# A change to a kernel

A Trainium2 kernel in Tile for eight cores. Each change is traced through the code before it is run; then its result is given, and at the end why.

## The inputs

From the reference program:

~~~python
kernel_name = 'mk_seq_preln_d1_jaxref_r4_c894bc'
~~~

The reference program's inputs, by name, type and shape, before any split over the cores:

~~~text
L0_attn_x: bfloat16 [4, 2048, 256]
L0_attn_wq: bfloat16 [256, 256]
L0_attn_bq: bfloat16 [256]
L0_attn_wk: bfloat16 [256, 256]
L0_attn_bk: bfloat16 [256]
L0_attn_wv: bfloat16 [256, 256]
L0_attn_bv: bfloat16 [256]
L0_attn_wo: bfloat16 [256, 256]
L0_attn_bo: bfloat16 [256]
L0_ffn_Wg: bfloat16 [8, 256, 256]
L0_ffn_Wu: bfloat16 [8, 256, 256]
L0_ffn_Wd: bfloat16 [8, 256, 256]
L0_ffn_Wr: bfloat16 [256, 8]
L0_ffn_temperature: bfloat16 [1]
~~~

## The kernel

This version passes the check below. Parts that the changes do not touch are left out, as marked.

~~~python
from concourse import bass, mybir
F32 = mybir.dt.float32
BF16 = mybir.dt.bfloat16
I32 = mybir.dt.int32
ALU = mybir.AluOpType
ACTF = mybir.ActivationFunctionType
ENG = mybir.EngineType
GOLDEN_CENTER = 0.36787944117144233
GOLDEN_LOWER = 0.5 - 0.28768207245178085
GOLDEN_UPPER = 0.5
def input_shard_spec():
    return {"L0_attn_x": (("core_a", "core_b"), None, None)}
MANUAL = {ENG.PE, ENG.DVE, ENG.Activation, ENG.Pool}
class Kern:
    CHUNKS = ((0, 256), (256, 256), (512, 256), (768, 128), (896, 128))
    WARM = 10
    KEEP = 600
    SPILL = 5
    LAG = 2
    def __init__(self, tc, ins, outs):
# ... lines 21 to 27 stand in the diff
        x = ins["L0_attn_x"]
        g = nc.gpsimd
        self.pid = nc.partition_id()
        self.par = self.pid % 2
        def load(name, shape, src, eng=None):
            t = cp.tile(shape, BF16, name=name)
            (eng or nc.sync).dma_start(out=t[:], in_=src)
            return t
        w2 = lambda n: ins["L0_attn_" + n][:, :].rearrange("(k p) n -> p k n", p=128)
        row = lambda n: ins["L0_attn_" + n][:].rearrange("(o n) -> o n", o=1)
        xin = lambda c: x[0, 512 * c:512 * (c + 1), :].rearrange("(j p) d -> p j d", p=128)
        xs0 = cp.tile([128, 4, 256], BF16, name="x0")
        for h, e in ((0, nc.sync), (1, nc.scalar)):
            e.dma_start(out=xs0[:, 2 * h:2 * h + 2, :], in_=xin(0)[:, 2 * h:2 * h + 2, :])
        self.x_sb = [xs0]
        self.wraw, self.brow = {}, {}
        self.wraw["wk"] = load("wk", [128, 2, 256], w2("wk"), nc.scalar)
        self.wraw["wq"] = load("wq", [128, 2, 256], w2("wq"), nc.sync)
        self.brow["bk"] = load("bk", [1, 256], row("bk"))
        self.brow["bq"] = load("bq", [1, 256], row("bq"))
        self.wraw["wv"] = load("wv", [128, 2, 256], w2("wv"), nc.sync)
        self.bvb = load("bvb", [128, 256], ins["L0_attn_bv"][:].partition_broadcast(128))
        for c in (1, 2, 3):
            self.x_sb.append(load(f"x{c}", [128, 4, 256], xin(c)))
        self.bob = load("bob", [128, 256], ins["L0_attn_bo"][:].partition_broadcast(128))
        self.tb = load("tb", [128, 1], ins["L0_ffn_temperature"][:].partition_broadcast(128))
        self.xo = cp.tile([128, 8, 256], BF16, name="xo")
        for i in range(8):
            nc.sync.dma_start(out=self.xo[:, i, :], in_=x[0, bass.ds(self.par + 256 * i, 128, step=2), :])
        self.wo = load("wo", [128, 2, 256], w2("wo"))
        self.wr = load("wr", [128, 2, 8], ins["L0_ffn_Wr"][:, :].rearrange("(k p) n -> p k n", p=128))
        self.wg = cp.tile([128, 8, 2, 256], BF16, name="wg")
        self.wu = cp.tile([128, 8, 2, 256], BF16, name="wu")
        self.wd = cp.tile([128, 8, 2, 256], BF16, name="wd")
        for e2 in range(4):
            for t, n in ((self.wg, "Wg"), (self.wu, "Wu"), (self.wd, "Wd")):
                nc.sync.dma_start(out=t[:, 2 * e2:2 * e2 + 2, :, :],
                                  in_=ins["L0_ffn_" + n][2 * e2:2 * e2 + 2, :, :].rearrange("e (k p) n -> p e k n", p=128))
        self.ident = cp.tile([128, 128], BF16, name="ident")
        g.memset(self.ident[:], 1.0)
        g.affine_select(out=self.ident[:], in_=self.ident[:], compare_op=ALU.is_equal, fill=0.0,
                        base=0, pattern=[[-1, 128]], channel_multiplier=1)
        self.mhalf = cp.tile([128, 4], F32, name="mhalf")
        g.memset(self.mhalf[:], -0.5)
        one = cp.tile([1, 1], BF16, name="one")
        nc.vector.memset(one[:], 1.0)
        act = cp.tile([1, 1], F32, name="act")
        nc.scalar.activation(out=act[:], in_=one[:], func=ACTF.Exp)
        self.wpad, self.bias = {}, {}
        brow = {}
        for n in ("wk", "wq"):
            w = cp.tile([128, 2, 16, 32], BF16, name=n + "p")
            (nc.vector if n == "wk" else g).memset(w[:].bitcast(I32), 0)
            self.wpad[n] = w
        for n in ("bk", "bq"):
            b = cp.tile([1, 16, 32], BF16, name=n + "p")
            g.memset(b[:].bitcast(I32), 0)
            brow[n] = b
        for n in ("wk", "wq"):
            nc.scalar.copy(self.wpad[n][:, :, :, 0:16], self.wraw[n][:].rearrange("p k (h i) -> p k h i", i=16))
        pt = self.ps.tile([128, 512], F32, name="pbias", tag="gu")
        for m, n in enumerate(("bk", "bq")):
            nc.scalar.copy(brow[n][:, :, 0:16], self.brow[n][:].rearrange("p (h i) -> p h i", i=16))
            bf = brow[n][:].rearrange("p h i -> p (h i)")
            for q in range(4):
                nc.tensor.matmul(pt[:, 4 * m + q:4 * m + q + 1], bf[:, 128 * q:128 * (q + 1)], one[:], start=True, stop=True)
            for k in range(2):
                nc.tensor.matmul(pt[:, 8 + 2 * m + k:9 + 2 * m + k], self.brow[n][:, 128 * k:128 * (k + 1)], one[:], start=True, stop=True)
        bs = cp.tile([128, 12], F32, name="bs")
        nc.scalar.copy(bs[:], pt[:, 0:12])
        self.bias = {"bk": bs[:, 0:4], "bq": bs[:, 4:8], "uk": bs[:, 8:10], "uq": bs[:, 10:12]}
    def init_v(self, c):
        g = self.nc.gpsimd
        g.memset(self.V[c][:].bitcast(I32), 0)
        g.memset(self.V[c][:, :, :, 16:17], 1.0)
    def init_kq(self, c):
        for q in range(4):
            self.nc.gpsimd.memset(self.QT[q][c][:].bitcast(I32), 0)
            self.nc.gpsimd.memset(self.KT[q][c][:].bitcast(I32), 0)
    def setup_mask(self):
        nc, cp = self.nc, self.const
# ... lines 109 to 115 left out
        g.tensor_copy(parf[:], two[:, bass.ds(nc.gpsimd.partition_id() % 2, 1)])
        itf = cp.tile([128, 64], F32, name="itf")
        g.tensor_copy(itf[:], it[:])
        self.mask = cp.tile([128, 2, 2, 64], BF16, name="mask")
        for a in range(2):
            for b in range(2):
                g.tensor_scalar(out=self.mask[:, a, b, :], in0=itf[:], scalar1=parf[:, 0:1], scalar2=0.0, op0=ALU.add, op1=ALU.is_ge)
    def bias_xo(self, i):
        self.nc.gpsimd.tensor_add(self.xo[:, i, :], self.xo[:, i, :], self.bob[:])
    def setup3(self):
        nc, cp = self.nc, self.const
        tf = cp.tile([128, 1], F32, name="tf")
        tb = self.tb
        nc.vector.tensor_copy(tf[:], tb[:])
        self.tinv = cp.tile([128, 1], F32, name="tinv")
        nc.vector.reciprocal(self.tinv[:], tf[:])
        nc.vector.tensor_scalar(out=self.tinv[:], in0=self.tinv[:], scalar1=0.5, scalar2=None, op0=ALU.mult)
    def ln_stats(self, src, n, name):
        nc, wp = self.nc, self.small
        st = wp.tile([128, n, 6], F32, name=name + "st")
        mv = wp.tile([128, n, 2], F32, name=name + "mv")
        for j in range(n):
            nc.vector.bn_stats(out=st[:, j, :], in_=src(j))
        for j in range(n):
            nc.vector.bn_aggr(out=mv[:, j, :], in_=st[:, j, :])
        v = wp.tile([128, n], F32, name=name + "v")
        nc.gpsimd.tensor_scalar(out=v[:], in0=mv[:, :, 1], scalar1=1.0, scalar2=1e-5, op0=ALU.mult, op1=ALU.add)
        r = wp.tile([128, n], F32, name=name + "r")
        nc.gpsimd.tensor_tensor(out=r[:], in0=v[:], in1=self.mhalf[:, 0:n], op=ALU.pow)
        return mv, r
    def mm(self, out, lhsT, rhs, start, stop, **kw):
        m = lhsT.shape[-1]
        for r in range(0, m, 32):
            self.nc.tensor.matmul(out[r:r + 32], lhsT[:, r:r + 32], rhs, start=start, stop=stop, **kw)
        self.cols += rhs.free_size()
    def tr(self, out, in_):
        for r in range(0, in_.shape[-1], 32):
            self.nc.tensor.transpose(out[r:r + 32], in_[:, r:r + 32], self.ident[:])
        self.cols += 128
    def ln_apply(self, src, dst, mv, r, n):
        for j in range(n):
            self.nc.vector.tensor_scalar(out=dst[:, j, :], in0=src(j), scalar1=mv[:, j, 0:1], scalar2=r[:, j:j + 1],
                                         op0=ALU.subtract, op1=ALU.mult)
    def proj0(self):
        nc = self.nc
        z = self.zero = self.const.tile([128, 512], BF16, name="zero")
        nc.vector.memset(z[:].bitcast(I32), 0)
        w = self.psd.tile([128, 2, 256], F32, name="pd")
        for _ in range(self.WARM):
            self.mm(w[:].rearrange("p a b -> p (a b)"), self.ident[:], z[:], True, True)
        x = self.x_sb[0]
        xn = self.work.tile([128, 4, 256], BF16, name="xn")
        st = [self.ln_stats(lambda j: x[:, 2 * h + j, :], 2, "l1") for h in range(2)]
        pts = [self.ps.tile([128, 2, 256], BF16, name="ptr", tag="gu") for h in range(2)]
        for h in range(2):
            mv, r = st[h]
            self.ln_apply(lambda j: x[:, 2 * h + j, :], xn[:, 2 * h:2 * h + 2], mv, r, 2)
            for t in range(2):
                for k in range(2):
                    self.tr(pts[h][:, k, 128 * t:128 * (t + 1)], xn[:, 2 * h + t, 128 * k:128 * (k + 1)])
        nc.scalar.copy(self.xnT[0][:, :, 0:256], pts[0][:])
        nc.vector.tensor_copy(self.xnT[0][:, :, 256:512], pts[1][:])
        wk = self.wpad["wk"][:].rearrange("p k h i -> p k (h i)")
        wq = self.wpad["wq"][:].rearrange("p k h i -> p k (h i)")
        def kq_k(g, eng):
            pk = self.ps.tile([128, 512], F32, name="pk", tag="gu")
            for k in range(2):
                self.mm(pk, wk[:, k, 128 * g:128 * (g + 1)], self.xnT[0][:, k, :], k == 0, k == 1)
            if eng is nc.scalar:
                nc.scalar.activation(out=self.KT[g][0][:], in_=pk[:], func=ACTF.Identity, bias=self.bias["bk"][:, g:g + 1], scale=1.0)
            else:
                nc.vector.tensor_scalar(out=self.KT[g][0][:], in0=pk[:], scalar1=self.bias["bk"][:, g:g + 1], scalar2=None, op0=ALU.add)
        def kq_q(g):
            pq = self.ps.tile([128, 256], F32, name="pq", tag="gu")
            for k in range(2):
                nc.tensor.matmul(pq[:], wq[:, k, 128 * g:128 * (g + 1)], self.xnT[0][:, k, bass.ds(self.par, 256, step=2)], start=(k == 0), stop=(k == 1))
            nc.vector.tensor_scalar(out=self.QT[g][0][:], in0=pq[:], scalar1=self.bias["bq"][:, g:g + 1], scalar2=None, op0=ALU.add)
        kq_k(0, nc.scalar)
        kq_q(0)
        V = self.v_pieces(0)
        return [lambda: kq_k(1, nc.vector), lambda: kq_q(1), V[0], V[1],
                lambda: kq_k(2, nc.vector), lambda: kq_q(2), lambda: kq_k(3, nc.vector), lambda: kq_q(3)]
    def v_pieces(self, c):
        nc = self.nc
        def p_v(h):
            def f():
                pv = self.ps.tile([128, 2, 256], F32, name="pv", tag="gu")
                for jj in range(2):
                    j = 2 * h + jj
                    for k in range(2):
                        self.mm(pv[:, jj, :], self.xnT[c][:, k, 128 * j:128 * (j + 1)], self.wraw["wv"][:, k, :], k == 0, k == 1)
                nc.vector.tensor_tensor(out=self.V[c][:, 2 * h:2 * h + 2, :, 0:16], in0=pv[:].rearrange("p j (h i) -> p j h i", i=16),
# ... lines 208 to 227 stand in the diff
                    self.tr(pt[:, k, 128 * j:128 * (j + 1)], xn[:, j, 128 * k:128 * (k + 1)])
            nc.vector.tensor_copy(self.xnT[c][:], pt[:])
        def spread(dst, src, h):
            for g in range(2):
                for r in range(4):
                    nc.sync.dma_start(out=dst[2 * h + g][c][32 * r:32 * r + 16, :], in_=src[64 * g + 16 * r:64 * g + 16 * r + 16, :])
        def p_k(h):
            def f():
                pk = self.ps.tile([128, 512], F32, name="pk", tag="gu")
                for k in range(2):
                    self.mm(pk, self.wraw["wk"][:, k, 128 * h:128 * (h + 1)], self.xnT[c][:, k, :], k == 0, k == 1)
                ku = self.work.tile([128, 512], BF16, name="ku")
                nc.vector.tensor_scalar(out=ku[:], in0=pk[:], scalar1=self.bias["uk"][:, h:h + 1], scalar2=None, op0=ALU.add)
                spread(self.KT, ku, h)
            return f
        def p_q(h):
            def f():
                pq = self.ps.tile([128, 256], F32, name="pq", tag="gu")
                for k in range(2):
                    nc.tensor.matmul(pq[:], self.wraw["wq"][:, k, 128 * h:128 * (h + 1)], self.xnT[c][:, k, bass.ds(self.par, 256, step=2)], start=(k == 0), stop=(k == 1))
                qu = self.work.tile([128, 256], BF16, name="qu")
# ... lines 249 to 255 stand in the diff
            res = [([(d, 0, 256), (d + 1, 64, 0), (d + 3, 192, 192)], 512, ((0, 1), (192, 2))), ([(d + 2, 128, 0)], 128, ((0, 1),))]
        else:
            extra = [(j, 0, 192 + n * i) for i, j in enumerate(range(d - d % 4, d))]
            res = [([(d, 0, 64), (d + 1, 64, 0)] + extra, 192 + n * len(extra), ((0, 2),))]
            d -= d % 4
        m = 512 // n
        for j in range(0, d, m):
            res.append(([(j + i, 0, n * i) for i in range(m)], 512, ()))
        return res
    def later(self, n, f):
        self.due.append([n, f])
    def run_due(self):
        for d in self.due:
            d[0] -= 1
        now = [f for n, f in self.due if n <= 0]
        self.due = [d for d in self.due if d[0] > 0]
        for f in now:
            f()
    def attn(self):
        nc = self.nc
        seq = []
        for c, (q0, nq) in enumerate(self.CHUNKS):
            for g in range(4):
                ps = self.pairs(q0, nq)
                done = 0
                tot = sum(len(p[0]) for p in ps)
                for n, (blks, w, masks) in enumerate(ps):
                    seq.append(dict(c=c, g=g, blks=blks, w=w, masks=masks, first=done, tot=tot, last=(n == len(ps) - 1), start=(n == 0), P={}))
                    done += len(blks)
        N = len(seq)
        left = {c: sum(1 for s in seq if s["c"] == c) for c in range(len(self.CHUNKS))}
# ... lines 287 to 299 stand in the diff
                    O = self.pso.tile([128, 512], F32, name="O")
                self.av(a, O)
                if a["last"]:
                    nq = self.CHUNKS[a["c"]][1]
                    ob = self.osb.tile([128, 256], BF16, name="Osb")
                    nc.vector.tensor_copy(ob[:, 0:nq], O[:, 0:nq])
# ... lines 306 to 333 stand in the diff
        q0, nq = self.CHUNKS[s["c"]]
        qt, qs = q0 // 256, q0 % 256
        S = self.pss.tile([128, 2, 512], F32, name="S")
        P = self.pp.tile([128, 2, 512], BF16, name="P")
        for (j, qo, col) in s["blks"]:
            for b in range(2):
# ... lines 340 to 350 stand in the diff
        nq = self.CHUNKS[s["c"]][1]
        for i, (j, qo, col) in enumerate(s["blks"]):
            for r in range(4):
                nc.tensor.matmul(O[32 * r:32 * r + 32, qo:nq], self.V[j // 4][:, j % 4, 4 * g + r, :], s["P"][r // 2][:, r % 2, col:col + nq - qo],
                                 start=(s["first"] + i == 0), stop=(s["first"] + i == s["tot"] - 1))
    def post(self, c, Osb):
        nc = self.nc
        q0, nq = self.CHUNKS[c]
        T = nq // 128
        st = {}
        def p1():
            for t in range(T):
                self.bias_xo(q0 // 128 + t)
            pt = self.ps.tile([128, 2, 16, 32], BF16, name="pot", tag="gu")
            for t in range(T):
                for g in range(4):
                    self.tr(pt[:, t, 4 * g:4 * g + 4, :].rearrange("p h i -> p (h i)"), Osb[g][:, 128 * t:128 * (t + 1)])
            rc = self.small.tile([128, 2, 16, 1], F32, name="rc")
            nc.vector.reciprocal(rc[:, 0:T], pt[:, 0:T, :, 16:17])
            on = self.work.tile([128, 2, 16, 16], BF16, name="on")
            for t in range(T):
                nc.vector.tensor_tensor(out=on[:, t], in0=pt[:, t, :, 0:16], in1=rc[:, t].to_broadcast([128, 16, 16]), op=ALU.mult)
            st["on"] = on
            self.later(1, p2)
        def p2():
            pt = self.ps.tile([128, 2, 256], BF16, name="pat", tag="gu")
            on = st["on"][:].rearrange("p t h i -> p t (h i)")
            for k in range(2):
                for t in range(T):
                    self.tr(pt[:, k, 128 * t:128 * (t + 1)], on[:, t, 128 * k:128 * (k + 1)])
            at = self.work.tile([128, 2, 256], BF16, name="at")
            nc.vector.tensor_copy(at[:, :, 0:nq], pt[:, :, 0:nq])
            st["at"] = at
            self.later(1, p3)
        def p3():
            px = self.ps.tile([128, 2, 256], F32, name="px", tag="gu")
            at = st["at"]
            for t in range(T):
                for k in range(2):
                    self.mm(px[:, t, :], at[:, k, 128 * t:128 * (t + 1)], self.wo[:, k, :], k == 0, k == 1)
            x1 = self.x1p.tile([128, 2, 256], F32, name="x1")
            i0 = q0 // 128
# ... lines 393 to 402 stand in the diff
                for t in range(T):
                    self.tr(pt[:, k, 128 * t:128 * (t + 1)], st["xn"][:, t, 128 * k:128 * (k + 1)])
            xt = self.x1p.tile([128, 2, 256], BF16, name="xt2")
            nc.vector.tensor_copy(xt[:, :, 0:nq], pt[:, :, 0:nq])
            st["xt"] = xt
            self.later(1, p5)
        def p5():
            pl = self.ps.tile([128, 2, 8], F32, name="pl", tag="gu")
# ... lines 411 to 419 stand in the diff
            wt = self.work.tile([16, 128], BF16, name="wt")
            nc.vector.tensor_copy(wt[0:8 * T], pw[0:8 * T])
            dr = self.dram.tile([16, 128], BF16, name=f"wdr{c}")
            nc.sync.dma_start(out=dr[0:8 * T], in_=wt[0:8 * T])
# ... lines 424 to 481 stand in the diff
                for i in range(2):
# ... lines 483 to 521 stand in the diff
                    y = self.work.tile([128, 2, 256], BF16, name="y")
# ... lines 523 to 550 stand in the diff
            cc.wait_inc(sem, inc, acquire=[rv[:]])
        o = self.out[:, 2 * q0:2 * (q0 + nq), :].rearrange("b (t p two) d -> two p b t d", two=2, p=128)
        for par in range(2):
            for b in range(4):
                nc.sync.dma_start(out=o[par, :, b], in_=rv[:, 2 * b + par, :].rearrange("p (t d) -> p t d", t=T))
    def run(self):
        tc = self.tc
        with (
            tc.sbuf_pool(name="const", bufs=1) as self.const,
            tc.sbuf_pool(name="work", bufs=2) as self.work,
# ... lines 561 to 567 stand in the diff
            tc.psum_pool(name="ps", bufs=2) as self.ps,
            tc.psum_pool(name="psd", bufs=1) as self.psd,
            tc.psum_pool(name="pso", bufs=1) as self.pso,
            tc.psum_pool(name="pss", bufs=2) as self.pss,
        ):
            with tc.manual_schedule(engines=MANUAL):
                cp = self.const
                self.xnT = [cp.tile([128, 2, 512], BF16, name=f"xnT{c}") for c in range(4)]
                self.KT = [[cp.tile([128, 512], BF16, name=f"KT{g}_{c}") for c in range(4)] for g in range(4)]
                self.QT = [[cp.tile([128, 256], BF16, name=f"QT{g}_{c}") for c in range(4)] for g in range(4)]
                self.V = [cp.tile([128, 4, 16, 32], BF16, name=f"V{c}") for c in range(4)]
# ... lines 579 to 589 stand in the diff
~~~

## The check

Each version is built for the chip and then run in the instruction-level simulator with its race detector on. The run must end, and the outputs must be finite and agree with the reference within bounds. A version can fail by a data race, a semaphore race, a deadlock, NaN or inf, wrong values, a read of memory that it has not written, or a refusal by the build. The simulator fills memory that was never written with NaN and refuses most reads of bytes that still belong to an earlier tile. Tile gives a tile its slot at its first write; tiles of one tag take their slots in the order in which the code first writes them, while other ready work may be reordered; a deadlock over slots is found when the kernel is built.

## Change 1, to the kernel above

~~~diff
--- before.py
+++ after.py
@@ -21,7 +21,8 @@
         self.tc, self.nc = tc, tc.nc
         self.ins, self.out = ins, outs[0]
         self.qa, self.qb, self.due = [], [], []
-        self.cols = 0
+        self.cols, self.gu = 0, 0
+        self.late, self.tiny, self.qd, self.scalers, self.downs = [], [], [], [], 0
     def setup(self):
         nc, tc, ins = self.nc, self.tc, self.ins
         cp = self.const
@@ -208,20 +209,19 @@
                                         in1=self.bvb[:].rearrange("p (o h i) -> p o h i", o=1, i=16).to_broadcast([128, 2, 16, 16]), op=ALU.add)
             return f
         return [p_v(0), p_v(1)]
-    def proj_pieces(self, c):
-        nc = self.nc
+    def ln_pieces(self, c):
+        x = self.x_sb[c]
         st = {}
-        x = self.x_sb[c]
         def p_st():
-            self.init_v(c)
-            self.init_kq(c)
             st["mv"], st["r"] = self.ln_stats(lambda j: x[:, j, :], 4, "l1")
         def p_ln():
-            xn = self.work.tile([128, 4, 256], BF16, name="xn")
-            self.ln_apply(lambda j: x[:, j, :], xn, st["mv"], st["r"], 4)
-            st["xn"] = xn
+            self.xn[c] = self.work.tile([128, 4, 256], BF16, name="xn")
+            self.ln_apply(lambda j: x[:, j, :], self.xn[c], st["mv"], st["r"], 4)
+        return p_st, p_ln
+    def proj_pieces(self, c):
+        nc = self.nc
         def p_tr():
-            xn = st["xn"]
+            xn = self.xn[c]
             pt = self.ps.tile([128, 2, 512], BF16, name="ptr", tag="gu")
             for j in range(4):
                 for k in range(2):
@@ -249,7 +249,7 @@
                 nc.vector.tensor_scalar(out=qu[:], in0=pq[:], scalar1=self.bias["uq"][:, h:h + 1], scalar2=None, op0=ALU.add)
                 spread(self.QT, qu, h)
             return f
-        return [p_st, p_ln, p_tr, p_k(0), p_q(0), p_k(1), p_q(1)] + self.v_pieces(c)
+        return [p_tr, p_k(0), p_q(0), p_k(1), p_q(1)] + self.v_pieces(c)
     def pairs(self, q0, n):
         d = q0 // 64
         if n == 256:
@@ -287,13 +287,28 @@
         O = None
         self.Osb = {}
         credit = 0.0
-        self.qk(seq[0], 0)
+        c0 = -1
+        self.qk(seq[0], 0)()
         for n in range(N + self.LAG):
             if n < N:
-                self.qk(seq[n], 1)
-            if n + 1 < N:
-                self.qk(seq[n + 1], 0)
-            self.cols = 0
+                self.qk(seq[n], 1)()
+            self.pop_tiny(2)
+            ex = self.qk(seq[n + 1], 0) if n + 1 < N else None
+            self.cols = self.gu = 0
+            if n < N:
+                c = seq[n]["c"]
+                rem = left[c]
+                if c != c0:
+                    c0 = c
+                    self.start_chunk(c)
+                todo = len(self.qa) + self.downs
+                credit = min(2.0, credit + todo / (rem + (self.SPILL if n + rem < N else 0))) if todo else 0.0
+                if self.qa:
+                    if credit >= 1 and self.qa[0][0]:
+                        self.qa.pop(0)[1]()
+                        credit -= 1
+            if ex:
+                ex()
             if n >= self.LAG:
                 a = seq[n - self.LAG]
                 if a["start"]:
@@ -306,28 +321,62 @@
                     self.Osb[a["g"]] = ob
                     if a["g"] == 3:
                         self.post(a["c"], dict(self.Osb))
+            self.pop_tiny(2)
             if n < N:
-                c = seq[n]["c"]
-                rem = left[c]
                 self.run_due()
                 for _ in range(-(-len(self.qb) // rem)):
                     self.qb.pop(0)()
-                if self.qa:
-                    credit += len(self.qa) / (rem + (self.SPILL if n + rem < N else 0))
-                    while credit >= 1 and self.qa:
-                        self.qa.pop(0)()
-                        credit -= 1
+                    self.pop_tiny(1)
+                while credit >= 1:
+                    if self.qa and not self.qa[0][0]:
+                        self.qa.pop(0)[1]()
+                    elif self.qd:
+                        self.qd.pop(0)()
+                        self.downs -= 1
+                    else:
+                        break
+                    credit -= 1
+                self.run_scale()
                 left[c] -= 1
-                if left[c] == 0 and self.proj:
-                    self.qb += self.proj.pop(0)
                 if n >= self.LAG and not a["last"]:
                     while self.cols < self.KEEP:
                         self.mm(O[:, 256:512], self.ident[:], self.zero[:, 0:256], False, False, skip_group_check=True)
-        self.tail = True
-        while self.due or self.qb or self.qa:
+            self.flush_late()
+        self.tail, self.fin = True, None
+        while not self.fin or self.downs:
             self.run_due()
             if self.qa:
-                self.qa.pop(0)()
+                self.qa.pop(0)[1]()
+            if self.qd:
+                self.qd.pop(0)()
+                self.downs -= 1
+            self.run_scale()
+            self.flush_late()
+            if not self.fin:
+                self.pop_tiny(99)
+        self.fin()
+        while self.due:
+            self.run_due()
+    def run_scale(self):
+        if self.scalers and self.scalers[0]():
+            self.scalers.pop(0)
+    def pop_tiny(self, k):
+        for _ in range(k):
+            if self.tiny:
+                self.tiny.pop(0)()
+    def flush_late(self):
+        while self.late:
+            self.late.pop(0)()
+            self.pop_tiny(1)
+    def start_chunk(self, c):
+        if c < 3:
+            self.qb += self.proj_pieces(c + 1)
+        if c < 2:
+            self.init_v(c + 2)
+            self.init_kq(c + 2)
+            a, b = self.ln_pieces(c + 2)
+            self.later(3, a)
+            self.later(5, b)
     def qk(self, s, u):
         nc = self.nc
         g, w = s["g"], s["w"]
@@ -340,11 +389,13 @@
                 r = 2 * u + b
                 nc.tensor.matmul(S[:, b, col:col + nq - qo], self.KT[g][j // 4][32 * r:32 * r + 32, 128 * (j % 4):128 * (j % 4 + 1)],
                                  self.QT[g][qt][32 * r:32 * r + 32, qs + qo:qs + nq], start=True, stop=True)
-        nc.scalar.activation(out=P[:, :, 0:w], in_=S[:, :, 0:w], func=ACTF.Exp, scale=0.25)
-        for col, m in s["masks"]:
-            v = P[:, :, col:col + 64 * m]
-            nc.gpsimd.tensor_mul(v, v, self.mask[:, :, 0:m, :].rearrange("p a b t -> p a (b t)"))
         s["P"][u] = P
+        def ex():
+            nc.scalar.activation(out=P[:, :, 0:w], in_=S[:, :, 0:w], func=ACTF.Exp, scale=0.25)
+            for col, m in s["masks"]:
+                v = P[:, :, col:col + 64 * m]
+                nc.gpsimd.tensor_mul(v, v, self.mask[:, :, 0:m, :].rearrange("p a b t -> p a (b t)"))
+        return ex
     def av(self, s, O):
         nc = self.nc
         g = s["g"]
@@ -393,10 +444,13 @@
             nc.vector.tensor_tensor(out=x1[:, 0:T], in0=px[:, 0:T], in1=self.xo[:, i0:i0 + T, :], op=ALU.add)
             st["x1"] = x1
             st["mv"], st["r"] = self.ln_stats(lambda t: x1[:, t, :], T, "l2")
+            self.later(1, p3b)
+        def p3b():
+            x1 = st["x1"]
             xn = self.work.tile([128, 2, 256], BF16, name="xn2")
             self.ln_apply(lambda t: x1[:, t, :], xn, st["mv"], st["r"], T)
             st["xn"] = xn
-            self.later(2, p4)
+            self.later(1, p4)
         def p4():
             pt = self.ps.tile([128, 2, 256], BF16, name="pxt", tag="gu")
             for k in range(2):
@@ -411,9 +465,12 @@
             for t in range(T):
                 for k in range(2):
                     self.mm(pl[:, t, :], st["xt"][:, k, 128 * t:128 * (t + 1)], self.wr[:, k, :], k == 0, k == 1)
-            st["W"] = self.route(pl, T)
-            self.ffn_pieces(c, st)
-            self.later(3, p6)
+            if c == len(self.CHUNKS) - 1:
+                self.route(pl, T, st, None)
+                self.fin = lambda: self.last_ffn(c, st)
+            else:
+                self.route(pl, T, st, lambda: self.later(1, p6))
+                self.ffn_pieces(c, st)
         def p6():
             pw = self.ps.tile([16, 128], BF16, name="pw", tag="gu")
             nc.tensor.transpose(pw[0:8 * T], st["W"][:, :, 0:T].rearrange("p e t -> p (e t)"), self.ident[:])
@@ -424,58 +481,54 @@
             wb = self.wbp.tile([128, 8, 256], BF16, name="wb")
             nc.sync.dma_start(out=wb[:, :, 0:nq], in_=dr[0:8 * T].rearrange("a q -> (a q)").partition_broadcast(128).rearrange("p (e q) -> p e q", e=8))
             st["wb"] = wb
+            self.later(2, lambda: st.update(ready=True))
         self.later(1, p1)
-    def route(self, pl, N):
+    def route(self, pl, N, st, done):
         nc, sp = self.nc, self.small
         v = nc.vector
         T = lambda n, k=8: sp.tile([128, N, k], F32, name=f"{n}{N}")
-        th, inh, z, ds, w, fb = (T(n) for n in ("th", "inh", "zone", "dist", "rw", "fb"))
+        th, z, d, ds, w, fb, m8, rp, fw, u = (T(n) for n in ("th", "zone", "d", "dist", "rw", "fb", "m8", "rep", "fw", "u"))
+        ws, no, rs = (T(n, 1) for n in ("ws", "no", "rs"))
+        last = done is None
+        W = st["W"] = sp.tile([128, 8, N], F32 if last else BF16, name=f"W{N}{last}")
         nc.scalar.activation(out=th[:], in_=pl[:, 0:N, :], func=ACTF.Tanh, scale=self.tinv[:, 0:1])
-        v.tensor_scalar(out=inh[:], in0=th[:], scalar1=0.5, scalar2=0.5, op0=ALU.mult, op1=ALU.add)
-        v.tensor_scalar(out=z[:], in0=inh[:], scalar1=GOLDEN_LOWER, scalar2=None, op0=ALU.is_ge)
-        v.scalar_tensor_tensor(out=z[:], in0=inh[:], scalar=GOLDEN_UPPER, in1=z[:], op0=ALU.is_le, op1=ALU.mult)
-        v.tensor_scalar(out=inh[:], in0=inh[:], scalar1=-GOLDEN_CENTER, scalar2=None, op0=ALU.add)
-        v.scalar_tensor_tensor(out=ds[:], in0=inh[:], scalar=-1.0, in1=inh[:], op0=ALU.mult, op1=ALU.max)
-        W = sp.tile([128, 8, N], BF16, name=f"W{N}")
-        def rest():
+        q = self.tiny.append
+        def exps():
             nc.scalar.activation(out=w[:], in_=ds[:], func=ACTF.Exp, scale=-10.0)
             nc.scalar.activation(out=fb[:], in_=ds[:], func=ACTF.Exp, scale=-1.0 / 0.3)
-            v.tensor_mul(w[:], w[:], z[:])
-            ws, no = T("ws", 1), T("no", 1)
-            v.tensor_reduce(out=ws[:], in_=w[:], axis=mybir.AxisListType.X, op=ALU.add)
-            v.tensor_scalar(out=no[:], in0=ws[:], scalar1=1e-8, scalar2=None, op0=ALU.is_lt)
-            m8, rep = T("m8"), T("rep")
+        def start():
+            q(lambda: v.tensor_scalar(out=d[:], in0=th[:], scalar1=0.5, scalar2=0.5 - GOLDEN_CENTER, op0=ALU.mult, op1=ALU.add))
+            q(lambda: v.scalar_tensor_tensor(out=ds[:], in0=d[:], scalar=-1.0, in1=d[:], op0=ALU.mult, op1=ALU.max))
+            q(lambda: v.tensor_scalar(out=z[:], in0=th[:], scalar1=2 * GOLDEN_LOWER - 1, scalar2=None, op0=ALU.is_ge))
+            q(lambda: v.scalar_tensor_tensor(out=z[:], in0=th[:], scalar=2 * GOLDEN_UPPER - 1, in1=z[:], op0=ALU.is_le, op1=ALU.mult))
+            q(lambda: self.later(1, lambda: (exps(), self.later(1, rest))))
+        def rest():
+            q(lambda: v.tensor_mul(w[:], w[:], z[:]))
             for t in range(N):
-                v.max(out=m8[:, t, :], in_=fb[:, t, :])
-            v.memset(m8[:, :, 2:8], 2.0)
+                q(lambda t=t: v.max(out=m8[:, t, :], in_=fb[:, t, :]))
+            q(lambda: v.tensor_reduce(out=ws[:], in_=w[:], axis=mybir.AxisListType.X, op=ALU.add))
+            q(lambda: v.memset(m8[:, :, 2:8], 2.0))
+            q(lambda: v.tensor_scalar(out=no[:], in0=ws[:], scalar1=1e-8, scalar2=None, op0=ALU.is_lt))
             for t in range(N):
-                v.match_replace(out=rep[:, t, :], in_to_replace=m8[:, t, :], in_values=fb[:, t, :], imm_value=0.0)
-            fw = T("fw")
-            v.tensor_sub(fw[:], fb[:], rep[:])
-            fs = T("fs", 1)
-            v.tensor_reduce(out=fs[:], in_=fw[:], axis=mybir.AxisListType.X, op=ALU.add)
-            v.tensor_scalar(out=fs[:], in0=fs[:], scalar1=1e-8, scalar2=None, op0=ALU.max)
-            v.reciprocal(fs[:], fs[:])
-            v.tensor_mul(fs[:], fs[:], no[:])
-            v.tensor_mul(fw[:], fw[:], fs[:].to_broadcast([128, N, 8]))
-            keep = T("keep", 1)
-            v.tensor_scalar(out=keep[:], in0=no[:], scalar1=-1.0, scalar2=1.0, op0=ALU.mult, op1=ALU.add)
-            v.tensor_mul(w[:], w[:], keep[:].to_broadcast([128, N, 8]))
-            v.tensor_add(w[:], w[:], fw[:])
-            v.tensor_reduce(out=ws[:], in_=w[:], axis=mybir.AxisListType.X, op=ALU.add)
-            v.tensor_scalar(out=ws[:], in0=ws[:], scalar1=1e-8, scalar2=None, op0=ALU.max)
-            v.reciprocal(ws[:], ws[:])
-            v.tensor_scalar(out=ws[:], in0=ws[:], scalar1=0.5, scalar2=None, op0=ALU.mult)
-            v.tensor_mul(W[:].rearrange("p e t -> p t e"), w[:], ws[:].to_broadcast([128, N, 8]))
-        self.later(1, rest)
-        return W
+                q(lambda t=t: v.match_replace(out=rp[:, t, :], in_to_replace=m8[:, t, :], in_values=fb[:, t, :], imm_value=0.0))
+            q(lambda: v.tensor_sub(fw[:], fb[:], rp[:]))
+            for t in range(N):
+                q(lambda t=t: v.scalar_tensor_tensor(out=u[:, t, :], in0=fw[:, t, :], scalar=no[:, t, :], in1=w[:, t, :], op0=ALU.mult, op1=ALU.add))
+            q(lambda: v.tensor_reduce(out=rs[:], in_=u[:], axis=mybir.AxisListType.X, op=ALU.add))
+            q(lambda: v.tensor_scalar(out=rs[:], in0=rs[:], scalar1=1e-8, scalar2=None, op0=ALU.max))
+            q(lambda: v.reciprocal(rs[:], rs[:]))
+            for t in range(N):
+                q(lambda t=t: v.tensor_scalar(out=W[:, :, t], in0=u[:, t, :], scalar1=rs[:, t, :], scalar2=0.5, op0=ALU.mult, op1=ALU.mult))
+            if done:
+                q(done)
+        self.later(1, start)
     def ffn_pieces(self, c, st):
         nc = self.nc
         q0, nq = self.CHUNKS[c]
         T = nq // 128
         ne = 256 // nq
         U = 8 // ne
-        H, A = {}, {}
+        H, A, HW = {}, {}, {}
         D = {}
         def mm(ps, w, u):
             for e in range(ne):
@@ -483,39 +536,48 @@
                     for k in range(2):
                         self.mm(ps[:, e, i, :], w[:, ne * u + e, k, 128 * i:128 * (i + 1)], st["xt"][:, k, 0:nq], k == 0, k == 1)
         shape = [128, ne, 2, nq]
+        def ps(name):
+            if self.tail:
+                t = self.pss.tile([128, 2, 512], F32, name="S")
+                return t[:, 0, :].rearrange("p (e i q) -> p e i q", e=ne, i=2)
+            return self.ps.tile(shape, F32, name=name, tag="gu")[:]
         def gate(u):
             def f():
-                pg = self.ps.tile(shape, F32, name="pg", tag="gu")
+                pg = ps("pg")
                 mm(pg, self.wg, u)
                 t = self.work.tile(shape, BF16, name="tanh", tag="tanh")
-                nc.scalar.activation(out=t[:], in_=pg[:], func=ACTF.Tanh, scale=0.5)
-                a = self.work.tile(shape, BF16, name="sil", tag="sil")
-                nc.vector.scalar_tensor_tensor(out=a[:], in0=t[:], scalar=1.0, in1=pg[:], op0=ALU.add, op1=ALU.mult)
-                A[u] = a
+                nc.scalar.activation(out=t[:], in_=pg, func=ACTF.Tanh, scale=0.5)
+                def fin():
+                    a = self.work.tile(shape, BF16, name="sil", tag="sil")
+                    nc.vector.scalar_tensor_tensor(out=a[:], in0=t[:], scalar=1.0, in1=pg, op0=ALU.add, op1=ALU.mult)
+                    A[u] = a
+                self.late.append(fin)
             return f
         def up(u):
             def f():
-                pu = self.ps.tile(shape, F32, name="pu", tag="gu")
+                pu = ps("pu")
                 mm(pu, self.wu, u)
-                h = self.hp.tile(shape, BF16, name="h", tag="h")
-                nc.vector.tensor_tensor(out=h[:], in0=pu[:], in1=A.pop(u)[:], op=ALU.mult)
-                H[u] = h
+                def fin():
+                    h = self.hp.tile(shape, BF16, name="h", tag="h")
+                    nc.vector.tensor_tensor(out=h[:], in0=pu, in1=A.pop(u)[:], op=ALU.mult)
+                    H[u] = h
+                self.late.append(fin)
             return f
         def scale(u):
             hw = self.hp.tile(shape, BF16, name="hw", tag="hw")
             w = st["wb"][:, ne * u:ne * (u + 1), 0:nq].rearrange("p e (o q) -> p e o q", o=1).to_broadcast(shape)
             nc.gpsimd.tensor_tensor(out=hw[:], in0=H[u][:], in1=w, op=ALU.mult)
-            H[u] = hw
+            HW[u] = hw
         def down(u):
             def f():
                 if u == 0:
                     D["d"] = self.psd.tile([128, 2, 256], F32, name="pd")
                 d = D["d"]
-                n, N = 0, ne * T * 2
+                n = 0
                 for e in range(ne):
                     for t in range(T):
                         for i in range(2):
-                            self.mm(d[:, t, :], H[u][:, e, i, 128 * t:128 * (t + 1)], self.wd[:, ne * u + e, i, :],
+                            self.mm(d[:, t, :], HW[u][:, e, i, 128 * t:128 * (t + 1)], self.wd[:, ne * u + e, i, :],
                                     u == 0 and n == 0, u == U - 1 and e == ne - 1 and i == 1, skip_group_check=True)
                             n += 1
                 if u == U - 1:
@@ -523,28 +585,67 @@
                     nc.vector.tensor_tensor(out=y[:, 0:T], in0=d[:, 0:T], in1=st["x1"][:, 0:T], op=ALU.add)
                     self.later(1, lambda: self.send(c, y))
             return f
-        def scaled(f, u):
-            def g():
-                if u >= 0:
-                    scale(u)
-                f()
-            return g
-        LAG = 3
-        for u in range(U + LAG):
-            if u < U:
-                self.qa.append(gate(u))
-                self.qa.append(scaled(up(u), u - LAG + 1))
-            else:
-                uu = u - LAG + 1
-                if uu < U:
-                    self.qa.append(lambda uu=uu: scale(uu))
-            if u >= LAG:
-                self.qa.append(down(u - LAG))
+        def next_scale():
+            u = D.setdefault("u", 0)
+            if u < U and st.get("ready") and u in H:
+                scale(u)
+                D["u"] += 1
+                self.qd.append(down(u))
+            return D["u"] == U
+        for u in range(U):
+            self.qa.append((True, gate(u)))
+            self.qa.append((False, up(u)))
+        self.scalers.append(next_scale)
+        self.downs += U
+    def last_ffn(self, c, st):
+        nc = self.nc
+        q0, nq = self.CHUNKS[c]
+        assert nq == 128
+        shape = [128, 2, 2, 128]
+        d = [self.pss.tile([128, 2, 512], F32, name="S") for _ in range(2)]
+        H = {}
+        def gu(u):
+            p = []
+            for w in (self.wg, self.wu):
+                t = self.ps.tile(shape, F32, name="pg", tag="gu")
+                for e in range(2):
+                    for i in range(2):
+                        for k in range(2):
+                            self.mm(t[:, e, i, :], w[:, 2 * u + e, k, 128 * i:128 * (i + 1)], st["xt"][:, k, 0:128], k == 0, k == 1)
+                p.append(t)
+            t = self.work.tile(shape, BF16, name="tanh", tag="tanh")
+            nc.scalar.activation(out=t[:], in_=p[0][:], func=ACTF.Tanh, scale=0.5)
+            a = self.work.tile(shape, BF16, name="sil", tag="sil")
+            nc.vector.scalar_tensor_tensor(out=a[:], in0=t[:], scalar=1.0, in1=p[0][:], op0=ALU.add, op1=ALU.mult)
+            h = H[u] = self.hp.tile(shape, BF16, name="h", tag="h")
+            nc.vector.tensor_tensor(out=h[:], in0=p[1][:], in1=a[:], op=ALU.mult)
+        def dn(u):
+            for e in range(2):
+                for i in range(2):
+                    self.mm(d[u // 2][:, u % 2, 256 * e:256 * (e + 1)], H[u][:, e, i, :], self.wd[:, 2 * u + e, i, :], i == 0, i == 1)
+        for u in range(5):
+            if u < 4:
+                gu(u)
+                self.pop_tiny(6)
+            if u:
+                dn(u - 1)
+            self.run_due()
+        while self.due or self.tiny:
+            self.run_due()
+            self.pop_tiny(99)
+        acc = st["x1"][:, 0, :]
+        y = self.work.tile([128, 2, 256], BF16, name="y")
+        wf = st["W"]
+        for e in range(8):
+            src = d[e // 4][:, (e // 2) % 2, 256 * (e % 2):256 * (e % 2) + 256]
+            out = y[:, 0, :] if e == 7 else acc
+            nc.vector.scalar_tensor_tensor(out=out, in0=src, scalar=wf[:, e, 0:1], in1=acc, op0=ALU.mult, op1=ALU.add)
+        self.send(c, y)
     def send(self, c, y):
         nc, tc = self.nc, self.tc
         q0, nq = self.CHUNKS[c]
         T = nq // 128
-        rv = self.const.tile([128, 8, 256 * T], BF16, name=f"rv{c}")
+        rv = self.rvp.tile([128, 8, 256 * T], BF16, name=f"rv{T}")
         with tc.collective(replica_groups=[list(range(8))], shared_outs=[rv[:]], sems=1) as cc:
             (sem,) = cc.sems
             inc = cc.remote_dma_broadcast_einops(rv[:], y[:, 0:T].rearrange("p t d -> p (t d)"), remote_sem=sem, repeat="R p f -> S p R f")
@@ -561,7 +662,8 @@
             tc.sbuf_pool(name="small", bufs=2) as self.small,
             tc.sbuf_pool(name="x1p", bufs=3) as self.x1p,
             tc.sbuf_pool(name="wbp", bufs=2) as self.wbp,
-            tc.sbuf_pool(name="hp", bufs=6) as self.hp,
+            tc.sbuf_pool(name="rvp", bufs=2) as self.rvp,
+            tc.sbuf_pool(name="hp", bufs=9) as self.hp,
             tc.sbuf_pool(name="osb", bufs=8) as self.osb,
             tc.sbuf_pool(name="pp", bufs=8) as self.pp,
             tc.tile_pool(name="dram", bufs=1, space=bass.MemoryType.DRAM) as self.dram,
@@ -579,11 +681,16 @@
                 self.tail = False
                 self.setup()
                 p0 = self.proj0()
+                self.xn = {}
                 self.init_v(0)
                 self.setup_mask()
+                st, ln = self.ln_pieces(1)
+                st()
+                self.later(2, ln)
+                self.init_v(1)
+                self.init_kq(1)
                 self.setup3()
-                self.qb += p0 + self.proj_pieces(1)
-                self.proj = [self.proj_pieces(2), self.proj_pieces(3)]
+                self.qb += p0
                 self.attn()
 def kernel(tc, ins, outs):
     Kern(tc, ins, outs).run()
~~~

### Trace

1. The hunks, in order.
 - `__init__`: new lists `late, tiny, qd, scalers`, counters `downs, gu`.
 - `ln_pieces` split from `proj_pieces`; `self.xn[c]`, tag xn, 2 slots.
 - `attn`: gate pieces before the delayed exp, DVE tails in `late`, routing ops in `tiny`, down pieces in `qd`; new tail loop; `start_chunk`.
 - `qk` returns `ex`; P is written there.
 - `p3b` inserted; `p5` splits off the last chunk.
 - `route`: new algebra, one DVE op per closure.
 - `ffn_pieces`: h and hw separate, `next_scale`; in the tail PSUM tag S.
 - `last_ffn`: down sums in both S tiles, weights applied afterwards.
 - `send`: rv from `rvp`, 2 slots; hp 6 to 9.
 - `run`: LN of chunk 1 queued before `attn`.

2. Does every projection still precede its reader? `pairs` gives 2, 4, 6, 4, 4 entries per g, so chunks start at n = 0, 8, 24, 48, 64 and N = 80. At n=0 `qb` holds 8+7 = 15 and rem is 8, so two pieces go: kq_k(1), kq_q(1). `qk(seq[2],0)` is emitted at n=1. V[0], V[1] go at n=1, before av(seq[0]) at n=2. Group 2 goes at n=2 for n=3, group 3 at n=3 for n=5. p_tr and p_k(0) of chunk 1 go at n=4, p_q(0) at n=5; seq[8] is read first at n=7. Chunk 2's pieces end at n=14 and chunk 3's at n=30. All writers come first.

3. Is `self.xn[c]` set and its slot free? `later(2, ln)` runs at n=1 and p_tr(1) at n=4. Chunk 2's `later(5, b)` runs at n=4, taking proj0's released slot; p_tr(2) is at n=8. xn3 comes at n=12, after xn1's transpose. `init_v(c + 2)` and `init_kq(c + 2)` precede their pieces by a chunk. Ordered.

4. Can `late` hold both gu slots against another piece? A gate keeps one until `flush_late`. Pieces from `run_due` and `qb` in between finish their own reads where they stand, so each can take the other slot, allocation being from a free pool. Example n=26: gate7, then pat, then a projection piece: pat's copy is emitted before the next matmul. An up goes last, and after an up `qa[0]` is a gate, which the while loop does not pop. At most two are held, and the flush ends the iteration.

5. Do the exp delays overrun S or P? Before `ex`, S holds seq[n] u1 and seq[n+1] u0; earlier exps are already emitted. P lives for n-2, n-1, n and one half of n+1: 7 of 8.

6. Can h or hw exhaust 9 slots? Chunk 0's `p5` falls at n=14. Credits then run 1.71, 2, 2, 1.82, and seven gate/up pairs finish by n=23; gate7 is at 26, up7 at 29. Its routing closures finish at n=20, p6 at 21, ready at 23. Scales go at 23 to 30, so 8 hw exist, with no down yet since credit is about 0.35 per trip. h peaks within 9.

7. Chunk 1's `p5` is at n=30; credits give down0 at n=32, down1 at 40, down2 at 42, down3 at 44. Its ready comes at 39, scales from 39. At n=43 scale 4 is the 13th hw and needs four downs, but three have been emitted. Is that a cycle? It waits for down3, PE at n=44. PE before it needs qk(44,1), qk(45,0), av(42) and up7. Masks occur on the first two entries of g=3, seq 42 and 43, whose Pool ops were emitted by n=43, before this scale. Entries 44 and 45 have none. DVE work there waits on no later Pool op. So Pool merely stalls.

8. The same test for the next ones: scale 5 (n=44) waits for down4 at n=45; scale 6 (n=45) for down5 at n=46; scale 7 (n=46) has seven downs. The next Pool mask is seq[48] at n=47. No cycle. For chunk 2, ready is near n=62 with five hw live, peaking around 7. Its eight h follow chunk 1's last scale at n=46. The slots hold.

9. Is routing equal? th ≥ 2L−1 and th ≤ 0 restate the zone test; d = 0.5·th + 0.5 − C. Old weights normalised fw then the sum; the new u = no·fw + w is normalised once, and fw cannot vanish because fb ≥ exp(−0.65/0.3). m8 is filled by `max` before its memset to 2.0, which no fb equals. Every tile (rp, ws, no, u, rs) is written by an earlier closure of the same FIFO list; exps run between `start` and `rest`. W is complete before `done` leads to p6. The factor 0.5 remains for silu.

10. Does the tail end? Chunk 3's p5 is near n=70, so its routing finishes in the main loop; p6's ready counter continues in the tail, and `downs` falls to 0. Chunk 4 sets `fin` in p5. If `tiny` is then idle, `last_ffn` drains `due` and `tiny` itself before reading `st["W"]`.

11. `last_ffn`: two gu tiles per u, both read before the next pair; d takes both S tiles after earlier S readers. In one bank e=0 completes i=0, 1 before e=1 starts; the Trainium skill (PSUM) says a new start clears bits, not data, so the finished half stays. The closing ops take one PSUM input, an fp32 [128,1] scalar, and acc in SBUF: legal on VectorE. In the tail, `t[:, 0, :]` is one 2 KiB bank.

12. x1p has 3 slots: chunk 3's x1 (n=67) follows chunk 0's y (n=47), chunk 4's follows chunk 1's y at n=68. Space: hp adds about 6 KiB, rv falls from 32 to 24 KiB.

13. rv of chunk 2 reuses chunk 0's slot while peers write remotely. Does anything hold peers off? `shared_outs=[rv[:]]` hands the tile to the collective, whose ready signals peers wait for; the slot's release depends on chunk 0's output DMAs.

14. No failure was followed to its end. The riskiest accesses are the 13th hw write, closed by down3 needing no later Pool work, and rv reuse, closed by `tc.collective(... shared_outs=[rv[:]])`. The forecast is that the version passes.

Verdict before the run: it passes the check (chance of passing: 79 in 100).

### Result

The version passed the check.

## Why change 1 passed

A near version read memory that it had not written, or went out of bounds:

~~~text
concourse.bass_interp.WorkerFailure: Worker process crashed during simulation: 1 (exit code 1), 2 (exit code 1), 3 (exit code 1), 4 (exit code 1), 5 (exit code 1), 6 (exit code 1), 7 (exit code 1), 8 (exit code 1)
Worker 1 raised RuntimeError: Attempt to read data for sbuf tensor dist1_5946 (id: 534) accessed memory that's uninitialized
(The other workers' errors are in this exception's `raised`, and on stderr.)
~~~

From that version to this one:

~~~diff
--- before.py
+++ after.py
@@ -502,5 +502,5 @@
             q(lambda: v.tensor_scalar(out=z[:], in0=th[:], scalar1=2 * GOLDEN_LOWER - 1, scalar2=None, op0=ALU.is_ge))
             q(lambda: v.scalar_tensor_tensor(out=z[:], in0=th[:], scalar=2 * GOLDEN_UPPER - 1, in1=z[:], op0=ALU.is_le, op1=ALU.mult))
-            self.later(1, lambda: (exps(), self.later(1, rest)))
+            q(lambda: self.later(1, lambda: (exps(), self.later(1, rest))))
         def rest():
             q(lambda: v.tensor_mul(w[:], w[:], z[:]))
@@ -630,7 +630,8 @@
             if u:
                 dn(u - 1)
-            while self.due and u < 3:
-                self.run_due()
-        self.pop_tiny(99)
+            self.run_due()
+        while self.due or self.tiny:
+            self.run_due()
+            self.pop_tiny(99)
         acc = st["x1"][:, 0, :]
         y = self.work.tile([128, 2, 256], BF16, name="y")
~~~

The place most easily broken is the order between routing's DVE closures, which now wait in `self.tiny`, and the exps that read their results. `exps()` reads `ds`, and `ds` is written by the second closure that `start` queues. The passing version puts the trigger in the same list: `q(lambda: self.later(1, lambda: (exps(), self.later(1, rest))))`. `pop_tiny` pops from the front, so the trigger can run only after the closures for `d`, `ds` and `z` have been emitted.

The near version called `self.later(1, ...)` directly inside `start`. A countdown then ran independently of the queue. Its `last_ffn` also drained `due` with `while self.due and u < 3:` before `self.pop_tiny(99)`, so the last chunk's exps could be emitted while the `ds` closure was still queued. The message names a read of uninitialised `dist1_5946`. `dist1` is `ds` with N = 1, so a one-block chunk; the last chunk is likely, since the differing drain lines serve it, though the message does not name the instruction.

In the passing version, `while self.due or self.tiny:` alternates both lists until empty, so `rest` and the closures that write `W` are emitted before `wf = st["W"]` is read. The deciding rule is the check's, which can fail a version for a read of memory not yet written, as it did for the read of `ds`: a tile's writer should be emitted before its reader.

The trace in hindsight. The forecast was right. Step 9 decided it, with "exps run between `start` and `rest`" and the FIFO list, and step 10 closed the drain; neither quoted the queued trigger that enforces it. Step 9's "fw cannot vanish because fb ≥ exp(−0.65/0.3)" holds, with a loose figure. `m8[:, :, 2:8]` is set to 2.0, so fw keeps only the top two values; d ranges from −0.368 to 0.632, so they are at least exp(−0.632/0.3), which lies above the step's bound. False, without effect: step 10's "p6's ready counter continues in the tail". With the credits of steps 6 and 7 carried on, chunk 3's p6 falls at n=76 and its ready at n=78, inside the main loop. Steps 6 and 7 rest on hand-run credits and left-out latencies; the pass settles only that the build found no slot deadlock. Step 13 rests on how the collective treats `shared_outs`; the pass leaves the chip open.

To carry over. When inline instructions become closures in a queue, check that whatever emits their reader is queued behind them, not started by a separate countdown, and that the final drain empties both lists together.
